# A change to a kernel

A Trainium2 kernel in Tile. Each change is traced through the code before it is run; then its result is given, and at the end why.

## The reference

~~~python
import numpy as np
import jax
import jax.numpy as jnp
def _softmax(x, axis=-1):
    return jax.nn.softmax(x, axis=axis)
def _gelu(x):
    return jax.nn.gelu(x, approximate=True)
def _silu(x):
    return jax.nn.silu(x)
def _sigmoid(x):
    return jax.nn.sigmoid(x)
def _layernorm(x, axis=-1, eps=1e-5):
    m = jnp.mean(x, axis=axis, keepdims=True)
    v = jnp.var(x, axis=axis, keepdims=True)
    return (x - m) / jnp.sqrt(v + eps)
def _scatter_add(tgt, idx, src, axis=0):
    return tgt.at[idx].add(src)
def _segment_sum(src, seg, n):
    return jax.ops.segment_sum(src, seg, n)
kernel_name = 'mk_adj_resnorm_d2_adj_128_08a8eb'
def setup_inputs(seed: int = 0):
    np.random.seed(seed)
    _w = jnp.asarray
    def _rec_inputs():
        import jax
        import jax.numpy as jnp
        _gk = jax.random.key(seed)
        x = -0.000929 + 1 * jax.random.normal(jax.random.fold_in(_gk, 1), (2708, 128), jnp.float32)
        _w = (1.0 + jnp.arange(2708, dtype=jnp.float32)) ** -0.5
        _w = _w / _w.mean()
        _pij = jnp.clip(0.00590842 * _w[:, None] * _w[None, :], 0.0, 1.0)
        _a = jax.random.uniform(jax.random.fold_in(_gk, 2), (2708, 2708)) < _pij
        _af = _a.astype(jnp.float32)
        adj = _af
        return x, adj
    x, adj = _rec_inputs()
    def _L0_gnn_setup():
        import jax, jax.numpy as jnp
        import numpy as np
        N, D = (8192, 128)
        EDGE_PROB = 0.005
        COS_EPS = 1e-08
        key = jax.random.key(seed)
        kx, ka = jax.random.split(key)
        x = jax.random.normal(kx, (N, D), dtype=jnp.float32)
        adj = (jax.random.uniform(ka, (N, N)) < EDGE_PROB).astype(jnp.float32)
        return {'t': jnp.float32(0.0), 'x': x, 'adj': adj, 'alpha': jnp.float32(0.5), 'beta': jnp.float32(1.0)}
    _L0_gnn_all = _L0_gnn_setup()
    _L0_gnn_in = {k: v for k, v in _L0_gnn_all.items() if k in ('t', 'alpha', 'beta', )}
    del _L0_gnn_all
    def _L1_gnn_setup():
        import jax, jax.numpy as jnp
        import numpy as np
        N_NODE = 4096
        N_FEA_IN = 128
        N_FEA_OUT = 128
        key = jax.random.key(seed)
        k_x, k_a, k_w, k_att = jax.random.split(key, 4)
        stdv_w = 1.0 / np.sqrt(N_FEA_OUT)
        stdv_a = 1.0 / np.sqrt(2 * N_FEA_OUT)
        X = jax.random.normal(k_x, (N_NODE, N_FEA_IN), dtype=jnp.float32)
        A = jax.random.uniform(k_a, (N_NODE, N_NODE), dtype=jnp.float32)
        W = jax.random.uniform(k_w, (N_FEA_IN, N_FEA_OUT), minval=-stdv_w, maxval=stdv_w, dtype=jnp.float32)
        a = jax.random.uniform(k_att, (1, 2 * N_FEA_OUT), minval=-stdv_a, maxval=stdv_a, dtype=jnp.float32)
        return {'X': X, 'A': A, 'W': W, 'a': a}
    _L1_gnn_all = _L1_gnn_setup()
    _L1_gnn_in = {k: v for k, v in _L1_gnn_all.items() if k in ('W', 'a', )}
    del _L1_gnn_all
    return {
        "x": x,
        "adj": adj,
        "L0_gnn_t": _L0_gnn_in["t"],
        "L0_gnn_alpha": _L0_gnn_in["alpha"],
        "L0_gnn_beta": _L0_gnn_in["beta"],
        "L1_gnn_W": _L1_gnn_in["W"],
        "L1_gnn_a": _L1_gnn_in["a"],
    }
def reference(x, adj, L0_gnn_t, L0_gnn_alpha, L0_gnn_beta, L1_gnn_W, L1_gnn_a):
    import jax
    import jax.numpy as jnp
    def _L0_gnn_ref(t, x, adj, alpha, beta):
        import jax, jax.numpy as jnp
        import numpy as np
        N, D = (8192, 128)
        EDGE_PROB = 0.005
        COS_EPS = 1e-08
        deg = jnp.clip(adj.sum(axis=1), 1.0)
        dis = deg ** (-0.5)
        adj_norm = dis[:, None] * adj * dis[None, :]
        diffusion = adj_norm @ x - x
        norms = jnp.maximum(jnp.linalg.norm(x, axis=-1), COS_EPS)
        sim = x @ x.T / (norms[:, None] * norms[None, :])
        attn = jax.nn.softmax(beta * sim * adj, axis=1)
        attn = jax.lax.stop_gradient(attn)
        return diffusion + jax.nn.sigmoid(alpha) * (attn @ x - x)
    def _L1_gnn_ref(X, A, W, a):
        import jax, jax.numpy as jnp
        import numpy as np
        N_NODE = 4096
        N_FEA_IN = 128
        N_FEA_OUT = 128
        XW = jnp.matmul(X, W)
        f = W.shape[1]
        s_col = jnp.matmul(XW, a[0, :f])
        s_row = jnp.matmul(XW, a[0, f:])
        Z1 = jax.nn.leaky_relu(s_row[:, None] + s_col[None, :], negative_slope=0.01)
        den = jnp.exp(Z1)
        num = jnp.matmul(A, den)
        att = jnp.where(num != 0, den / jnp.where(num != 0, num, 1.0), 0.0)
        H = jnp.matmul(A, jnp.matmul(att, XW))
        return H
    x = _layernorm(x + _L0_gnn_ref(L0_gnn_t, x, adj, L0_gnn_alpha, L0_gnn_beta), axis=-1)
    x = _layernorm(x + _L1_gnn_ref(x, adj, L1_gnn_W, L1_gnn_a), axis=-1)
    return x
_drawn_inputs = setup_inputs
def setup_inputs(seed=0):
    import zlib
    import numpy as np
    out = dict(_drawn_inputs(seed))
    spreads = {}
    factors = {}
    for name, (base, spread) in spreads.items():
        noise = np.random.default_rng([zlib.crc32(name.encode()), seed]).standard_normal(out[name].shape)
        drawn = base * np.exp(spread * noise) if base else spread * noise
        out[name] = jnp.asarray(drawn.astype(out[name].dtype))
    for name, factor in factors.items():
        out[name] = (out[name] * factor).astype(out[name].dtype)
    return out
~~~

## The kernel

This version passes the check below. Parts that the changes do not touch are left out, as marked.

~~~python
from contextlib import ExitStack
import concourse.bass as bass
import concourse.tile as tile
from concourse import mybir
from concourse.bass import ts
from concourse.masks import make_identity
from concourse._compat import with_exitstack
F32 = mybir.dt.float32
AF = mybir.ActivationFunctionType
ALU = mybir.AluOpType
AX = mybir.AxisListType
PSUM = bass.MemoryType.PSUM
P = 128
N = 2708
D = 128
NB = (N + P - 1) // P
NP = NB * P
LAST = N - (NB - 1) * P
SW = 512
NS = (N + SW - 1) // SW
LN_EPS = 1e-5
LEAK = 0.01
FAR = -1e30
# ... lines 24 to 30 stand in the diff
LIMIT = 16.0
STEEP = 30.0
@with_exitstack
def grouped(
    ctx: ExitStack,
    tc: tile.TileContext,
    x: bass.AP,
    adj: bass.AP,
    adj_t: bass.AP,
    alpha: bass.AP,
    beta: bass.AP,
    w: bass.AP,
    a_t: bass.AP,
    xw_d: bass.AP,
    g_d: bass.AP,
    out: bass.AP,
):
    nc = tc.nc
    def pool(name, bufs=1, space=None, side="left", stack=ctx):
        kw = {"space": space} if space else {}
        return stack.enter_context(
            tc.tile_pool(name=name, bufs=bufs, side=side, reuse_waits="tile", **kw)
# ... lines 53 to 55 left out
    def width(s):
        return min(SW, N - s * SW)
# ... lines 58 to 70 left out
    ident = const.tile([P, P], F32, name="ident")
    make_identity(nc, ident)
# ... lines 73 to 78 left out
    a_sb = const.tile([P, 2], F32, name="a_sb")
    nc.scalar.dma_start(a_sb, a_t)
    beta_sb = const.tile([P, 1], F32, name="beta_sb")
    nc.scalar.dma_start(beta_sb, beta.to_broadcast([P, 1]))
    gentle = const.tile([P, 1], F32, name="gentle")
    nc.vector.tensor_scalar(gentle, beta_sb, STEEP, -STEEP, ALU.min, ALU.max)
    sig = const.tile([P, 1], F32, name="sig")
    nc.scalar.dma_start(sig, alpha.to_broadcast([P, 1]))
    nc.scalar.activation(sig, sig, AF.Exp, scale=-1.0)
    nc.vector.tensor_scalar(sig, sig, 1.0, None, ALU.add)
    nc.vector.reciprocal(sig, sig)
    wa_bc = const.tile([P, 2, P], F32, name="wa_bc")
    def counted(name, pattern, base, step, size):
        t = const.tile([P, size], F32, name=name)
        nc.gpsimd.iota(
            t, pattern, base=base, channel_multiplier=step,
# ... lines 95 to 101 stand in the diff
    nc.vector.tensor_scalar(pad, node, N - 0.5, 1e6, ALU.is_gt, ALU.mult)
    from_n = const.tile([P, NB], F32, name="from_n")
    nc.vector.tensor_scalar(from_n, node, float(-N), None, ALU.add)
    after_node = const.tile([P, 2], F32, name="after_node")
    nc.vector.tensor_scalar(after_node, node[:, 0:2], 1.0, None, ALU.add)
    after = const.tile([P, P], F32, name="after")
    nc.gpsimd.affine_select(
        out=after, in_=ones, compare_op=ALU.is_gt, fill=0.0, base=0,
        pattern=[[1, P]], channel_multiplier=-1,
    )
    going = const.tile([P, NG, NB], F32, name="going")
    nc.gpsimd.memset(going, 1.0)
    nc.gpsimd.memset(going[:, :, 0], 0.0)
    row0, row1, rest, head = (
        const.tile([P, 1], F32, name=n) for n in ("row0", "row1", "rest", "head")
    )
    nc.vector.tensor_scalar(row0, node[:, 0:1], 0.0, None, ALU.is_equal)
    nc.vector.tensor_scalar(row1, node[:, 0:1], 1.0, None, ALU.is_equal)
    nc.vector.tensor_scalar(rest, node[:, 0:1], 1.5, None, ALU.is_gt)
    nc.vector.tensor_scalar(head, node[:, 0:1], 1.5, None, ALU.is_lt)
    four = const.tile([P, 32], F32, name="four")
    nc.vector.tensor_reduce(four, ident.rearrange("p (q g) -> p g q", q=4), AX.X, ALU.add)
    floor = const.tile([P, 1], F32, name="floor")
    nc.vector.tensor_scalar(floor, node[:, 0:1], 1.0, 0.25, ALU.is_equal, ALU.mult)
    for q in range(1, 4):
        at = small.tile([P, 1], F32, tag="at", name="at")
        nc.vector.tensor_scalar(
            at, node[:, 0:1], 32.0 * q + 1, 0.25, ALU.is_equal, ALU.mult
        )
        nc.vector.tensor_tensor(floor, floor, at, ALU.add)
# ... lines 132 to 134 left out
    cnt = const.tile([P, NS, 2, 2], F32, name="cnt")
# ... lines 136 to 138 left out
    def pinned(engine, op, *args, **kwargs):
        with ExitStack() as e:
            if engine in latest:
                e.enter_context(tc.issue_after(latest[engine].ins))
            latest[engine] = op(*args, **kwargs)
    strict = []
    def mm(op, *args, **kwargs):
        if strict:
            pinned("PE", op, *args, **kwargs)
        else:
            op(*args, **kwargs)
    def dve(op, *args, **kwargs):
        if strict:
            pinned("DVE", getattr(nc.vector, op), *args, **kwargs)
        else:
            getattr(nc.vector, op)(*args, **kwargs)
    def over(t, m, n):
        return t.unsqueeze(2).to_broadcast([P, m, n])
    def along(t, m, n):
        return t.unsqueeze(1).to_broadcast([P, m, n])
    def to_rows(acc, v, nb, ps):
        t = lp.tile([P, SW], F32, tag="to_rows", name="tr_sb", bufs=2)
        if v < nb * P:
            nc.gpsimd.memset(t[:, v : nb * P], 0.0)
        nc.scalar.copy(t[:, :v], acc[:, :v])
        rows = ps.tile([P, SW // P, P], F32, tag="tp", name="tr_ps")
        for b in range(nb):
            mm(nc.tensor.transpose, rows[:, b, :], t[:, ts(b, P)], ident)
        return rows
    def layernorm_stats(h, nb):
# ... lines 169 to 174 left out
        nc.scalar.activation(rstd[:, :nb], mv[:, :nb, 1], AF.Sqrt, bias=eps)
        dve("reciprocal", rstd[:, :nb], rstd[:, :nb])
        return mv, rstd
    def normalized(dst, h, mv, rstd, b, r=P):
        dve(
            "tensor_scalar", dst[:r], h[:r, b, :], mv[:r, b, 0:1], rstd[:r, b : b + 1],
            ALU.subtract, ALU.mult,
# ... lines 182 to 184 left out
    def load_strip(s, pl, pieces=2):
        v = width(s)
        t = pl.tile([P, NB, v if s == NS - 1 else SW], F32, tag="strip", name=f"strip{s}")
        src = adj_t[:, s * SW : s * SW + v].rearrange("(b p) i -> p b i", p=P)
        for k in range(pieces):
            h0, h1 = NB * k // pieces, NB * (k + 1) // pieces
            nc.sync.dma_start(t[:, h0:h1, :v], src[:, h0:h1, :])
# ... lines 192 to 199 left out
    with ExitStack() as es:
# ... lines 201 to 209 left out
        ss = small.tile([P, NB], F32, tag="ss", name="ss", bufs=1)
        strips[order[0]] = load_strip(order[0], strip_a, 4)
        for b0, b1 in parts:
            xs, r = x_sb[:, b0:b1, :], ss[:, b0:b1]
            nc.vector.tensor_tensor(xn[:, b0:b1, :], xs, xs, ALU.mult)
            nc.vector.tensor_reduce(r, xn[:, b0:b1, :], AX.X, ALU.add)
# ... lines 216 to 218 left out
            nc.vector.tensor_tensor(
                xn[:, b0:b1, :], xs, r.unsqueeze(2).to_broadcast([P, b1 - b0, D]), ALU.mult
            )
        for s in range(NS):
            nb = blocks(s)
            tp = ps_tp.tile([P, SW // P, P], F32, tag="tp", name="xn_ps")
            for b in range(nb):
                nc.tensor.transpose(tp[:, b, :], xn[:, s * 4 + b, :], ident)
# ... lines 227 to 230 left out
        def degree(ib):
            z = pn.tile([P, NB * P], F32, tag="row", name="row")
            nc.sync.dma_start(z[:, :N], adj[ts(ib, P), :])
            nc.scalar.activation(
                z[:, :N], z[:, :N], AF.Copy, accum_out=deg[:, ib : ib + 1]
            )
        def attended(s, acc, total):
            v, nb = width(s), blocks(s)
            sums = ps_tp.tile([P, SW // P, P], F32, tag="tp", name="sums")
            for b in range(nb):
                nc.tensor.matmul(
                    sums[:, b, 0:1], total[:, ts(b, P)], ones[:, 0:1], start=True, stop=True
# ... lines 243 to 246 left out
            rows = to_rows(acc, v, nb, ps_tp)
            for b in range(nb):
                ib = s * 4 + b
                r = att[:, ib, :]
                nc.vector.scalar_tensor_tensor(
                    r, rows[:, b, :], rsum[:, b : b + 1], r, ALU.mult, ALU.add
                )
        wt_ps = ps_mm.tile([P, SW], F32, tag="mm", name="wt_ps")
        nc.tensor.transpose(wt_ps[:, :P], w_sb, ident)
        w_t = pa.tile([P, D], F32, name="w_t")
        nc.scalar.copy(w_t, wt_ps[:, :P])
        wa_ps = ps_mm.tile([P, SW], F32, tag="mm", name="wa_ps")
# ... lines 259 to 261 left out
        nc.vector.tensor_copy(wa_bc, wa.unsqueeze(2).to_broadcast([P, 2, P]))
        nc.vector.tensor_tensor(wa, wa, wa, ALU.mult)
        spread_ps = ps_mm.tile([P, SW], F32, tag="mm", name="spread_ps")
# ... lines 265 to 268 left out
        nc.vector.tensor_scalar(up, node[:, 0:2], 0.5, None, ALU.add)
        nc.vector.tensor_scalar(down, node[:, 0:2], -1.0, Q - 0.5, ALU.mult, ALU.add)
        nc.scalar.activation(up, up, AF.Ln)
        nc.scalar.activation(down, down, AF.Ln)
        nc.scalar.activation(spread, spread_ps[:, 0:1], AF.Sqrt)
        nc.vector.tensor_tensor(up, up, down, ALU.subtract)
        nc.vector.tensor_scalar(spread, spread, 0.55, None, ALU.mult)
        nc.vector.tensor_scalar(theta, up, spread, None, ALU.mult)
        for b, far, op in ((0, -100.0, ALU.is_lt), (1, 100.0, ALU.is_gt)):
# ... lines 278 to 280 left out
            nc.vector.tensor_tensor(
                theta[:, b : b + 1], theta[:, b : b + 1], edge, ALU.add
# ... lines 283 to 286 left out
        for n, s in enumerate(order):
            v, nb = width(s), blocks(s)
            st = strips[s]
            if n + 1 < NS:
# ... lines 291 to 294 left out
            total = lp.tile([P, SW], F32, tag="total", name="total", bufs=2)
# ... lines 296 to 298 left out
            for jb in range(NB):
                sim = ps_mm.tile([P, SW], F32, tag="mm", name="sim")
                nc.tensor.matmul(
                    sim[:, :v], xn_t[:, ts(jb, P)], xn_t[:, s * SW : s * SW + v],
# ... lines 303 to 309 left out
                nc.scalar.activation(p_t[:, :v], z[:, :v], AF.Exp, bias=shift)
# ... lines 311 to 315 left out
                nc.gpsimd.tensor_tensor(
                    total[:r, :v], total[:r, :v], p_t[:r, :v], ALU.add
# ... lines 318 to 321 left out
                if jb % 5 == 4 and todo:
                    degree(todo.pop(0))
                if n == NS - 1 and jb == 11:
# ... lines 325 to 328 left out
                if n == NS - 1 and jb in (15, 18, 20, 21):
# ... lines 330 to 332 left out
                    nc.vector.tensor_tensor(
                        xs, xs,
                        dis[:, b0:scaled].unsqueeze(2).to_broadcast([P, scaled - b0, D]),
# ... lines 336 to 356 left out
    def total_early(kb):
        a = nat.tile([P, KEPT * SW], F32, tag="nat", name="nat")
        nc.gpsimd.dma_start(a, adj_t[ts(kb, P), : KEPT * SW])
        for q in range(4):
            mm(
# ... lines 362 to 364 left out
                tile_position=(0, 32 * q), skip_group_check=True,
            )
    def total_kept(kb):
        for q in range(NS - KEPT):
            s = KEPT + q
            mm(
# ... lines 371 to 373 left out
                tile_position=(0, 32 * q), skip_group_check=True,
            )
    def tally(s, src, lim, op, k):
        for h in range(2):
            junk = work2.tile([P, SW], F32, tag="junk", name="junk")
            dve(
                "tensor_scalar", junk[:, : width(s)], src[:, : width(s)], lim[:, h : h + 1], 0.0, op,
                ALU.add, accum_out=cnt[:, s, k, h : h + 1],
# ... lines 382 to 384 left out
    def fill(pattern):
        for c in pattern:
            f, kb = (kept if c == "k" else others).pop(0)
            f(kb)
    nxt_b = late.tile([P, Q], F32, name="nxt_b")
    def spread_out(t, n):
        ps = ps_acc.tile([P, SW], F32, tag="acc", name="spread_ps")
        for c in range(n):
            mm(
                nc.tensor.matmul, ps[:, ts(c, P)], t[:, c : c + 1].to_broadcast([P, P]),
                ident, start=True, stop=True,
            )
        return ps
    def reached(ct_ps):
        nxt = small.tile([P, 2], F32, tag="nxt", name="nxt")
        for h in range(2):
            more = work2.tile([P, SW], F32, tag="junk", name="more")[:, :Q]
            dve("tensor_scalar", more, ct_ps[:, :Q], ct[:, h : h + 1], None, ALU.subtract)
            dve(
                "scalar_tensor_tensor", more, ct_ps[:, Q:], ct[:, 2 + h : 3 + h], more,
                ALU.subtract, ALU.max,
            )
            fits = work2.tile([P, SW], F32, tag="junk", name="fits")[:, :Q]
            dve(
                "tensor_scalar", fits, more, G + 0.5, 0.0, ALU.is_lt, ALU.add,
# ... lines 410 to 415 left out
    for s in range(NS):
        v, nb = width(s), blocks(s)
        if 2 <= s + 1 < NS - 1:
# ... lines 419 to 431 left out
        if s == NS - 1:
            strict.append(s)
        rows = to_rows(acc, v, nb, ps_tp)
        h = work2.tile([P, SW // P, D], F32, tag="h", name="h")
        for b in range(nb):
            ib = s * 4 + b
            dve(
                "scalar_tensor_tensor", h[:, b, :], rows[:, b, :], dis[:, ib : ib + 1], att[:, ib, :],
                ALU.mult, ALU.add,
# ... lines 441 to 446 left out
        if strict:
            fill("ekkk")
        tp = ps_tp.tile([P, SW // P, P], F32, tag="tp", name="x1_ps")
        for b in range(nb):
            mm(nc.tensor.transpose, tp[:, b, :], x1[:, s * 4 + b, :], ident)
# ... lines 452 to 457 left out
        for k, lim, op in ((1, ntheta, ALU.is_ge), (0, theta, ALU.is_le)):
            pb = ps_mm.tile([P, SW], F32, tag="mm", name="sb_ps")
            mm(
# ... lines 461 to 464 left out
            pbs.append(pb)
        if strict:
            dve("tensor_reduce", ct, cnt.rearrange("p s k h -> p (k h) s"), AX.X, ALU.add)
            fill("k")
            ct_ps = spread_out(ct, 4)
            fill("k")
        nc.scalar.activation(sr_b[:, cols], pbs[0][:, :wide], AF.Copy, scale=1.0 - LEAK)
        for pb, dst in zip(pbs, (sr_p, sc_p)):
            for b in range(nb):
                ib = s * 4 + b
                junk = work2.tile([P, P], F32, tag="picked", name="picked", bufs=2)
                dve(
                    "scalar_tensor_tensor", junk, pb[:, ts(b, P)], 1.0, ident, ALU.mult,
# ... lines 478 to 481 left out
        nc.scalar.activation(e2_p[:, mine], low[:, mine], AF.Exp, scale=LEAK)
# ... lines 483 to 486 left out
        pn = ps_mm.tile([P, SW // P, D], F32, tag="mm", name="xw_ps")
        for b in range(nb):
            mm(
                nc.tensor.matmul, pn[:, b, :], x1_t[:, ts(b, P)], w_sb,
# ... lines 491 to 493 left out
        if strict:
            nc.scalar.copy(xw[:, :nb, :], pn[:, :nb, :])
# ... lines 496 to 505 left out
    fill("kekkekkekkekkk")
# ... lines 507 to 512 left out
    tmp = pool("tmp", side="right", stack=sort)
    ps_x = pool("ps_x", 2, PSUM, stack=sort)
    e1_p = tab.tile([P, NB], F32, name="e1_p")
    nc.scalar.activation(e1_p, low, AF.Exp)
    vk = tmp.tile([P, NB], F32, name="vk")
    dve("scalar_tensor_tensor", vk, sr_p, -1.0, pad, ALU.mult, ALU.add)
    vj = tmp.tile([P, NB], F32, name="vj")
    dve("tensor_tensor", vj, sc_p, pad, ALU.add)
    back = tab.tile([P, NB], F32, name="back")
    dve("tensor_tensor", back, live, e2_p, ALU.mult)
    ons = {"k": (3, None), "j": (2, None)}
    for name, (m, _) in ons.items():
        t = tmp.tile([P, m, NB, 32], F32, name=name + "_ons")
        nc.gpsimd.memset(t[:, :, :, NG:], 0.0)
        ons[name] = t
    ends = tmp.tile([P, NG], F32, name="ends")
    dve("tensor_copy", ends[:, 0:1], nxt_b[:, 0:1])
    for g in range(1, NG):
        junk = tmp.tile([P, Q], F32, tag="more", name="junk")
        dve(
# ... lines 533 to 539 stand in the diff
            "tensor_scalar", hit, ends, after_node[:, h : h + 1], theta[:, h : h + 1],
            ALU.is_equal, ALU.mult,
        )
        mm(
            nc.tensor.matmul, thr_ps[:, :NG], ones, hit, start=(h == 0), stop=(h == 1)
        )
    fill("kkk")
    thr = tmp.tile([P, NG + 1], F32, name="thr")
    nc.gpsimd.memset(thr[:, 0:1], -1e9)
    dve("tensor_copy", thr[:, 1:], thr_ps[:, :NG])
    def beyond(name, v):
        gt = tmp.tile([P, NG + 1, NB], F32, name=name + "_gt")
        dve("tensor_tensor", gt, along(v, NG + 1, NB), over(thr, NG + 1, NB), ALU.is_gt)
        return gt
    def grouped_by(name, gt):
        hot = tmp.tile([P, NG, NB], F32, name=name + "_hot")
        dve("tensor_tensor", hot, gt[:, :NG, :], gt[:, 1:, :], ALU.subtract)
        run = tmp.tile([P, NG, NB], F32, name=name + "_run")
        dve(
            "tensor_tensor_scan",
            run.rearrange("p g b -> p (g b)"), going.rearrange("p g b -> p (g b)"),
            hot.rearrange("p g b -> p (g b)"), 0.0, ALU.mult, ALU.add,
        )
        of = tab.tile([P, NG], F32, name=name + "_of")
        dve("tensor_copy", of, run[:, :, NB - 1])
        ahead = ps_x.tile([P, SW], F32, tag="ahead", name="ahead", bufs=2)
        mm(nc.tensor.matmul, ahead[:, :NG], after, of, start=True, stop=True)
# ... lines 567 to 580 stand in the diff
            dve(
                "tensor_tensor", onp, over(at[:, b0:b1], b1 - b0, P),
                along(col, b1 - b0, P), ALU.is_equal,
            )
            halves += [onp[:, b, :] for b in range(b1 - b0)]
        return halves
    def valued(name, k, hot, val):
        for b in range(NB):
# ... lines 589 to 621 stand in the diff
        return idx
    k_gt = beyond("k", vk)
    k_hot, k_run, k_ahead, k_of = grouped_by("k", k_gt)
    valued("k", 1, k_hot, e1_p)
    valued("k", 2, k_hot, e2_p)
# ... lines 627 to 638 stand in the diff
            out=ring[g % RING][P - G :, :],
            out_offset=None,
            in_=adj_t[:, :],
            in_offset=bass.IndirectOffsetOnAxis(ap=k_no[:G, g : g + 1], axis=0),
            bounds_check=NP - 1,
            oob_is_err=False,
        )
    def gather_xw(g):
        nc.gpsimd.indirect_dma_start(
            out=xws[:, g, :],
            out_offset=None,
            in_=xw_d[:, :],
            in_offset=bass.IndirectOffsetOnAxis(ap=j_no[:, g : g + 1], axis=0),
            bounds_check=NP - 1,
            oob_is_err=False,
        )
    j_onp = placed("j", j_hot, j_run, j_ahead)
    carried = tmp.tile([P, 2, SW], F32, name="carried")
    for r0, r1, k, c in ((0, P, 0, early), (0, 64, 1, SW), (64, 96, 1, width(NS - 1))):
        dve(
            "tensor_scalar", carried[r0:r1, k, :c], tot[r0:r1, k, :c], floor[r0:r1], None,
            ALU.max,
        )
    l0.close()
    main = ExitStack()
    ring_p = pool("ring", stack=l1)
    xws = ring_p.tile([P, NG, D], F32, name="xws")
    ring = [ring_p.tile([P, N], F32, name=f"ring{k}") for k in range(RING)]
    for q in range(4):
        nc.sync.dma_start(
            ring[0][:2, q * early : (q + 1) * early],
            carried[32 * q : 32 * q + 2, 0, :early],
        )
    for q in range(NS - KEPT):
        s = KEPT + q
        nc.sync.dma_start(
# ... lines 675 to 687 stand in the diff
    g_s = tab.tile([P, NG], F32, name="g_s")
    nc.scalar.activation(g_s, c_s, AF.Exp)
    j_no = rows_of_table("j", j_tab, P)
    nc_s = tab.tile([P, NG], F32, name="nc_s")
# ... lines 692 to 698 stand in the diff
    dve("tensor_scalar", g_r[:NG], g_ps[:NG, :P], LIMIT, -LIMIT, ALU.min, ALU.max)
    nc.scalar.activation(g_r[:NG], g_r[:NG], AF.Exp, scale=1.0 - LEAK)
    nc.sync.dma_start(g_d, g_r[:NG, 2:])
    sort.close()
    flow = pool("flow", stack=main)
    m_p = pool("m_p", side="right", stack=l1)
    tails = flow.tile([P, NG, N - TAIL], F32, name="tails")
    ps_num = pool("ps_num", 3, PSUM, stack=l1)
# ... lines 707 to 813 stand in the diff
    mt = turn.tile([P, NB * P], F32, tag="t", name="mt")
    nc.gpsimd.memset(mt[:, N:], 0.0)
    for s, i0, i1 in strips_m:
        eng = nc.vector.tensor_copy if s % 2 else nc.scalar.copy
        eng(mt[:, i0:i1], accs[s][:, : i1 - i0])
    def rows_of(t, b0, n):
        rows = ps_num.tile([P, SW // P, P], F32, tag="num", name="rows")
        for b in range(n):
            nc.tensor.transpose(rows[:, b, :], t[:, ts(b, P)], ident)
        return rows
    for b0 in range(0, NB, 4):
        n = min(4, NB - b0)
        rows = rows_of(mt[:, b0 * P :], b0, n)
        nc.vector.tensor_tensor(
            m_sb[:, b0 : b0 + n, :], rows[:, :n, :], over(back[:, b0 : b0 + n], n, D), ALU.mult
# ... lines 829 to 832 left out
    lens_ps = ps_num.tile([P, SW], F32, tag="num", name="lens_ps")
    nc.tensor.matmul(lens_ps[:, : 2 * NG], ones, lens, start=True, stop=True)
    no = tab.tile([P, 4], F32, name="no")
    nc.vector.tensor_reduce(no[:, 0:1], lens_ps[:, : 2 * NG], AX.X, ALU.max)
    nc.vector.tensor_scalar(no[:, 0:1], no[:, 0:1], G + 0.5, None, ALU.is_gt)
    nc.vector.tensor_reduce(no[:, 1:2], lens_ps[:, NG : 2 * NG], AX.X, ALU.add)
    nc.vector.tensor_scalar(no[:, 1:2], no[:, 1:2], float(N), None, ALU.not_equal)
    wild = tab.tile([P, 3], F32, name="wild")
    for k, src in enumerate((sr_p, sc_p)):
        nc.vector.tensor_reduce(
            wild[:, k : k + 1], src, AX.X, ALU.max, apply_absolute_value=True
        )
    nc.vector.tensor_scalar(wild[:, 2:3], beta_sb, LIMIT / STEEP, None, ALU.mult)
    nc.vector.tensor_reduce(
        no[:, 2:3], wild, AX.X, ALU.max, apply_absolute_value=True
    )
    nc.vector.tensor_scalar(no[:, 2:3], no[:, 2:3], LIMIT, None, ALU.is_gt)
    nc.vector.tensor_reduce(no[:, 3:4], no[:, :3], AX.X, ALU.add)
    no_ps = ps_num.tile([P, SW], F32, tag="num", name="no_ps")
# ... lines 852 to 856 left out
    def rows_at(kb, n, p0, p1):
        return adj_t[kb * P : (kb + n) * P, p0:p1].rearrange("(b p) i -> p b i", p=P)
    last = hp.tile([P, NB, N - TAIL], F32, name="last")
    nc.gpsimd.dma_start(last, rows_at(0, NB, TAIL, N))
    for p0, p1 in PARTS:
        w_ = p1 - p0
        hs = [(h, h + min(SW, w_ - h)) for h in range(0, w_, SW)]
        hacc = [ps_m.tile([P, SW], F32, tag="m", name="h_acc") for _ in hs]
        step = 2048 // w_
        for kb in range(0, NB, step) if p0 < TAIL else (0,):
            n = min(step, NB - kb)
            if p0 < TAIL:
                a = ring[k % RING][:, : n * w_].rearrange("p (b i) -> p b i", b=n)
                k += 1
                nc.sync.dma_start(a, rows_at(kb, n, p0, p1))
            else:
                a, n = last, NB
            for b in range(n):
                for acc, (h0, h1) in zip(hacc, hs):
# ... lines 876 to 880 left out
        ib = p0 // P
# ... lines 882 to 884 left out
        for acc, (h0, h1) in zip(hacc, hs):
            nc.scalar.copy(ht[:, h0:h1], acc[:, : h1 - h0])
        hh = hp.tile([P, 8, D], F32, tag="hh", name="hh")
        for b0 in range(0, nb, 4):
            n = min(4, nb - b0)
            rows = rows_of(ht[:, b0 * P :], b0, n)
            nc.vector.tensor_tensor(
                hh[:, b0 : b0 + n, :], rows[:, :n, :], x1[:, ib + b0 : ib + b0 + n, :], ALU.add
# ... lines 893 to 896 left out
        full = min(nb, N // P - ib)
        nc.scalar.dma_start(
            out[p0 : p0 + full * P, :].rearrange("(b p) d -> p b d", p=P), hh[:, :full, :]
        )
        if full < nb:
            nc.scalar.dma_start(out[p0 + full * P : N, :], hh[:LAST, full, :])
# ... lines 903 to 916 left out
):
    nc = tc.nc
    const = ctx.enter_context(tc.tile_pool(name="const", bufs=1))
    work = ctx.enter_context(tc.tile_pool(name="work", bufs=2))
    small = ctx.enter_context(tc.tile_pool(name="small", bufs=4))
    strip_a = ctx.enter_context(tc.tile_pool(name="strip_a", bufs=1))
    ps_mm = ctx.enter_context(tc.tile_pool(name="ps_mm", bufs=3, space=PSUM))
    ps_acc = ctx.enter_context(tc.tile_pool(name="ps_acc", bufs=2, space=PSUM))
    ps_tp = ctx.enter_context(tc.tile_pool(name="ps_tp", bufs=3, space=PSUM))
    def width(s):
        return min(SW, N - s * SW)
# ... lines 928 to 931 left out
    ident = const.tile([P, P], F32, name="ident")
    make_identity(nc, ident)
# ... lines 934 to 940 left out
    nc.scalar.dma_start(beta_sb, beta.to_broadcast([P, 1]))
    sig = const.tile([P, 1], F32, name="sig")
    nc.scalar.dma_start(sig, alpha.to_broadcast([P, 1]))
    nc.scalar.activation(sig, sig, AF.Exp, scale=-1.0)
    nc.vector.tensor_scalar(sig, sig, 1.0, None, ALU.add)
    nc.vector.reciprocal(sig, sig)
    a_bc = const.tile([P, 2, P], F32, name="a_bc")
    nc.vector.tensor_copy(a_bc, a_sb.unsqueeze(2).to_broadcast([P, 2, P]))
    att = const.tile([P, NB, D], F32, tag="att_den", name="att", bufs=2)
# ... lines 950 to 954 left out
    def strip(s):
        if s not in strips:
# ... lines 957 to 962 left out
            src = adj_t[:, s * SW : s * SW + v].rearrange("(b p) i -> p b i", p=P)
            h = NB // 2
            nc.sync.dma_start(t[:, :h, :v], src[:, :h, :])
            nc.sync.dma_start(t[:, h:, :v], src[:, h:, :])
            strips[s] = t
        return strips[s]
    def to_rows(acc, v, nb):
        t = work.tile([P, SW], F32, tag="to_rows", name="tr_sb")
        if v < nb * P:
            nc.gpsimd.memset(t[:, v : nb * P], 0.0)
        nc.scalar.copy(t[:, :v], acc[:, :v])
        rows = ps_tp.tile([P, SW // P, P], F32, tag="tp", name="tr_ps")
        for b in range(nb):
            nc.tensor.transpose(rows[:, b, :], t[:, ts(b, P)], ident)
        return rows
    def layernorm_stats(h, nb):
# ... lines 979 to 984 left out
        nc.scalar.activation(rstd[:, :nb], mv[:, :nb, 1], AF.Sqrt, bias=eps)
# ... lines 986 to 989 left out
    with tc.tile_pool(name="pa", bufs=1) as pa, tc.tile_pool(
        name="pz", bufs=3
    ) as pz, tc.tile_pool(name="pt", bufs=2) as pt:
# ... lines 993 to 996 left out
        nc.vector.tensor_reduce(ss, xn, AX.X, ALU.add)
# ... lines 998 to 1000 left out
        nc.vector.tensor_tensor(
            xn, x_sb, ss.unsqueeze(2).to_broadcast([P, NB, D]), ALU.mult
        )
        for s in range(NS):
            nb = blocks(s)
            tp = ps_tp.tile([P, SW // P, P], F32, tag="tp", name="xn_ps")
            for b in range(nb):
                nc.tensor.transpose(tp[:, b, :], xn[:, s * 4 + b, :], ident)
# ... lines 1009 to 1012 left out
        for pr in range(NB // 2):
            p_t = pt.tile([P, NB, 2 * P], F32, tag="pT", name="p_t")
            rsum = small.tile([P, 2], F32, tag="rsum", name="rsum")
            for t in range(2):
                ib = 2 * pr + t
                z = pz.tile([P, NP], F32, tag="z", name="z")
                nc.sync.dma_start(z[:, :N], adj[ts(ib, P), :])
                nc.gpsimd.memset(z[:, N:], 0.0)
                nc.scalar.activation(
                    z[:, :N], z[:, :N], AF.Copy, accum_out=deg[:, ib : ib + 1]
                )
                for s in range(NS):
                    v = width(s)
                    sim = ps_mm.tile([P, SW], F32, tag="mm", name="sim")
                    nc.tensor.matmul(
                        sim[:, :v],
                        xn_t[:, ts(ib, P)],
# ... lines 1030 to 1038 left out
                nc.vector.tensor_reduce(nmax, z[:, :N], AX.X, ALU.max, negate=True)
                nc.scalar.activation(
                    z[:, :N], z[:, :N], AF.Exp, bias=nmax, accum_out=rsum[:, t : t + 1]
                )
                for g in range(NS):
                    nb = blocks(g)
                    tp = ps_tp.tile([P, SW // P, P], F32, tag="tp", name="p_ps")
                    for b in range(nb):
                        nc.tensor.transpose(
                            tp[:, b, :], z[:, ts(g * 4 + b, P)], ident
                        )
                    to = p_t[:, g * 4 : g * 4 + nb, ts(t, P)]
                    if g % 2:
                        nc.vector.tensor_copy(to, tp[:, :nb, :])
                    else:
                        nc.scalar.copy(to, tp[:, :nb, :])
# ... lines 1055 to 1063 left out
            rows = to_rows(acc, 2 * P, 2)
            nc.vector.reciprocal(rsum, rsum)
            for t in range(2):
                ib = 2 * pr + t
                r = att[:, ib, :]
                nc.vector.scalar_tensor_tensor(
                    r, rows[:, t, :], rsum[:, t : t + 1], x_sb[:, ib, :],
                    ALU.mult, ALU.subtract,
# ... lines 1072 to 1078 left out
    nc.vector.tensor_tensor(
        x_sb, x_sb, dis.unsqueeze(2).to_broadcast([P, NB, D]), ALU.mult
    )
    strip_pools.append(ctx.enter_context(tc.tile_pool(name="strip_b", bufs=1)))
    late = ctx.enter_context(tc.tile_pool(name="late", bufs=1))
    work2 = ctx.enter_context(tc.tile_pool(name="work2", bufs=2))
# ... lines 1085 to 1094 left out
    for s in range(NS):
# ... lines 1096 to 1106 left out
        rows = to_rows(acc, v, nb)
# ... lines 1108 to 1130 left out
        pw = ps_mm.tile([P, SW], F32, tag="mm", name="xwt_ps")
# ... lines 1132 to 1134 left out
        pn = ps_mm.tile([P, SW // P, D], F32, tag="mm", name="xw_ps")
# ... lines 1136 to 1140 left out
        pp = ps_mm.tile([P, SW // P, 2], F32, tag="mm", name="s_ps")
# ... lines 1142 to 1151 left out
            pb = ps_mm.tile([P, SW], F32, tag="mm", name="sb_ps")
# ... lines 1153 to 1190 left out
    accs = {}
    def weigh(s, jb, r):
        v, nb = width(s), blocks(s)
        if jb == 0:
            accs[s] = ps_acc.tile([P, SW], F32, tag="acc", name="m_acc")
        nc.tensor.matmul(
            accs[s][:, :v], xw[:, jb, :], r, start=(jb == 0), stop=(jb == NB - 1)
        )
        if jb == NB - 1:
            rows = to_rows(accs.pop(s), v, nb)
            nc.vector.tensor_copy(m_sb[:, s * 4 : s * 4 + nb, :], rows[:, :nb, :])
    den = den_columns(0)
    waiting = None
    for n, (s, jb) in enumerate(units):
# ... lines 1205 to 1208 left out
        num = ps_mm.tile([P, SW], F32, tag="mm", name="num")
# ... lines 1210 to 1219 left out
        if waiting is not None:
            weigh(*waiting)
        waiting = (s, jb, ratio(num, s, jb))
    weigh(*waiting)
    for s in range(NS):
# ... lines 1225 to 1235 left out
        rows = to_rows(acc, v, nb)
# ... lines 1237 to 1254 left out
def kernel(x, adj, L0_gnn_t, L0_gnn_alpha, L0_gnn_beta, L1_gnn_W, L1_gnn_a):
# ... lines 1256 to 1271 left out
    args = [
        nc.dram_tensor(n, a.shape, mybir.dt.from_np(a.dtype), kind="ExternalInput").ap()
# ... lines 1274 to 1276 left out
    g_d = nc.dram_tensor("g_d", (NG, G), F32, kind="Internal").ap()
# ... lines 1278 to 1284 left out
~~~

## The check

Each version is built for the chip and then run in the instruction-level simulator with its race detector on. The run must end, and the outputs must be finite and agree with the reference within bounds. A version can fail by a data race, a semaphore race, a deadlock, NaN or inf, wrong values, a read of memory that it has not written, or a refusal by the build. The simulator fills memory that was never written with NaN and refuses most reads of bytes that still belong to an earlier tile. Tile gives a tile its slot at its first write; tiles of one tag take their slots in the order in which the code first writes them, while other ready work may be reordered; a deadlock over slots is found when the kernel is built.

## Change 1, to the kernel above

~~~diff
--- before.py
+++ after.py
@@ -24,7 +24,8 @@
 G = 126
 NG = 24
 Q = 256
-RING = 5
+RING = 4
+LAG = 3
 TAIL = (NS - 1) * SW
 PARTS = ((0, 1024), (1024, 2048), (2048, TAIL), (TAIL, N))
 KEPT = 3
@@ -95,7 +96,7 @@
             allow_small_or_imprecise_dtypes=True,
         )
         return t
-    col = counted("col", [[1, P]], 0, 0, P)
+    col = counted("col", [[1, P]], -1, 0, P)
     bound_no = counted("bound_no", [[1, Q]], 1, 0, Q)
     node = counted("node", [[P, NB]], 0, 1, NB)
     pad = const.tile([P, NB], F32, name="pad")
@@ -533,7 +534,7 @@
             "scalar_tensor_tensor", junk, bound_no, ends[:, g - 1 : g], nxt_b,
             ALU.is_equal, ALU.mult, accum_out=ends[:, g : g + 1],
         )
-    thr_ps = ps_x.tile([P, SW], F32, tag="x", name="thr_ps")
+    thr_ps = ps_x.tile([P, SW], F32, tag="x", name="thr_ps", bufs=2)
     for h in range(2):
         hit = tmp.tile([P, NG], F32, tag=f"hit{h}", name="hit")
         dve(
@@ -567,14 +568,14 @@
         return hot, run, ahead, of
     def placed(name, hot, run, ahead):
         dve(
-            "tensor_tensor", ons[name][:, 0, :, :NG], hot.rearrange("p g b -> p b g"),
-            over(from_n, NB, NG), ALU.mult,
+            "tensor_tensor", ons[name][:, 0, :, :NG].rearrange("p b g -> p g b"), hot,
+            along(from_n, NG, NB), ALU.mult,
         )
         dve("tensor_tensor", run, run, over(ahead[:, :NG], NG, NB), ALU.add)
-        dve("tensor_tensor", run, run, hot, ALU.mult)
+        own = tmp.tile([P, NB, NG], F32, tag="own", name=name + "_own")
+        dve("tensor_tensor", own.rearrange("p b g -> p g b"), run, hot, ALU.mult)
         at = tmp.tile([P, NB], F32, name=name + "_at")
-        dve("tensor_reduce", at, run.rearrange("p g b -> p b g"), AX.X, ALU.add)
-        dve("tensor_scalar", at, at, 1.0, None, ALU.add)
+        dve("tensor_reduce", at, own, AX.X, ALU.add)
         halves = []
         for b0, b1 in ((0, 12), (12, NB)):
             onp = tmp.tile([P, b1 - b0, P], F32, tag=f"onp{b0}", name=f"{name}_onp{b0}")
@@ -589,33 +590,31 @@
             nc.scalar.activation(
                 ons[name][:, k, b, :NG], hot[:, :, b], AF.Identity, scale=val[:, b : b + 1]
             )
-    tables = {
-        name: (
-            ps_x.tile([P, SW], F32, tag="x", name=name + "_tps"),
-            tmp.tile([P, 3, P], F32, name=name + "_t"),
-            ps_x.tile([P, SW], F32, tag="sel", name=name + "_sel", bufs=2),
-        )
-        for name in "kj"
-    }
-    def table(name, onp, v0, v1, p0=0):
-        ps, t, sel = tables[name]
-        for v in range(v0, v1):
-            for b in range(NB):
+    def table(name, onp, values, ps, p0=0, between=""):
+        t = tmp.tile([P, len(values), P], F32, name=f"{name}_t{values[0]}")
+        for bs in (range(12), range(12, NB)):
+            for b in bs:
                 q = b % 4
-                mm(
-                    nc.tensor.matmul, ps[32 * q : 32 * q + 32, ts(v, P)],
-                    ons[name][:, v, b, :], onp[b], start=(b < 4), stop=(b + 4 >= NB),
-                    tile_position=(0, 32 * q), skip_group_check=True,
-                )
-        nc.scalar.copy(
-            t[:, v0:v1, :].rearrange("p v n -> p (v n)"), ps[:, v0 * P : v1 * P]
-        )
-        for v in range(v0, v1):
+                for v, o in zip(values, ps):
+                    mm(
+                        nc.tensor.matmul, o[32 * q : 32 * q + 32, :],
+                        ons[name][:, v, b, :], onp[b], start=(b < 4), stop=(b + 4 >= NB),
+                        tile_position=(0, 32 * q), skip_group_check=True,
+                    )
+        for n, o in enumerate(ps):
+            nc.scalar.copy(t[:, n, :], o)
+        fill(between)
+        sel = ps_x.tile([P, SW], F32, tag="sel", name=name + "_sel", bufs=2)
+        for n in range(len(values)):
             mm(
-                nc.tensor.matmul, sel[: P - p0, ts(v, NG)], t[:, v, p0:], four[:, :NG],
+                nc.tensor.matmul, sel[: P - p0, ts(n, NG)], t[:, n, p0:], four[:, :NG],
                 start=True, stop=True,
             )
-        return sel[:, : 3 * NG].rearrange("p (v n) -> p v n", n=NG)
+        return sel[:, : len(values) * NG].rearrange("p (v n) -> p v n", n=NG), t
+    def banks(*tags):
+        return [
+            ps_x.tile([P, SW], F32, tag=tag, name="tab_ps", bufs=2)[:, :P] for tag in tags
+        ]
     def rows_of_table(name, o, n):
         idx = tab.tile([P, NG], mybir.dt.uint32, name=name + "_no")
         dve("tensor_scalar", idx[:n], o[:n, 0, :], float(N), None, ALU.add)
@@ -627,12 +626,11 @@
     fill("ekkekkee")
     j_gt = beyond("j", vj)
     k_onp = placed("k", k_hot, k_run, k_ahead)
-    k_tab = table("k", k_onp, 0, 1, P - G)
+    k_tab, _ = table("k", k_onp, [0], banks("x"), P - G)
     j_hot, j_run, j_ahead, j_of = grouped_by("j", j_gt)
     k_no = rows_of_table("k", k_tab, G)
     valued("j", 1, j_hot, sc_p)
-    table("k", k_onp, 1, 3)
-    fill("eee")
+    k_tab, _ = table("k", k_onp, [1, 2], banks("x", "ahead"), between="eee")
     assert not kept and not others, (len(kept), len(others))
     def gather(g):
         nc.gpsimd.indirect_dma_start(
@@ -675,13 +673,13 @@
             ring[0][:2, s * SW : s * SW + width(s)],
             carried[32 * q : 32 * q + 2, 1, : width(s)],
         )
-    for g in range(RING):
+    for g in range(2):
         gather(g)
     kt = tab.tile([P, 2, NG], F32, name="kt")
-    dve("tensor_scalar", kt[:, 0, :], k_tab[:, 1, :], row0, None, ALU.add)
-    dve("tensor_scalar", kt[:, 1, :], k_tab[:, 2, :], row1, None, ALU.subtract)
+    dve("tensor_scalar", kt[:, 0, :], k_tab[:, 0, :], row0, None, ALU.add)
+    dve("tensor_scalar", kt[:, 1, :], k_tab[:, 1, :], row1, None, ALU.subtract)
     e1_s, e2_s = kt[:, 0, :], kt[:, 1, :]
-    j_tab = table("j", j_onp, 0, 2)
+    j_tab, j_t = table("j", j_onp, [0, 1], banks("x", "ahead"))
     c_s = tab.tile([P, NG], F32, name="c_s")
     dve("tensor_scalar", c_s, j_tab[:, 1, :], LIMIT, -LIMIT, ALU.min, ALU.max)
     dve("tensor_scalar", c_s, c_s, 1.0 - LEAK, None, ALU.mult)
@@ -692,7 +690,7 @@
     dve("tensor_scalar", nc_s, c_s, -1.0, None, ALU.mult)
     g_ps = ps_x.tile([P, SW], F32, tag="ahead", name="g_ps", bufs=2)
     mm(
-        nc.tensor.matmul, g_ps[:NG, :P], four[:, :NG], tables["j"][1][:, 1, :],
+        nc.tensor.matmul, g_ps[:NG, :P], four[:, :NG], j_t[:, 1, :],
         start=True, stop=True,
     )
     g_r = tmp.tile([P, P], F32, name="g_r")
@@ -707,107 +705,96 @@
     ps_m = pool("ps_m", 5, PSUM, stack=l1)
     m_sb = m_p.tile([P, NB, D], F32, name="m_sb")
     wt = m_p.tile([P, NG, P], F32, name="wt")
-    g_b = m_p.tile([P, NG, G], F32, name="g_b")
-    def weights(gs, g0, src):
-        for g in gs:
-            dve(
-                "tensor_scalar", wt[:, g, 2:], src[:, g - g0, :], e1_s[:, g : g + 1],
-                e2_s[:, g : g + 1], ALU.mult, ALU.subtract,
-            )
-        rows = wt[:, gs[0] : gs[-1] + 1, 2:]
-        dve("tensor_scalar", rows, rows, 0.0, None, ALU.max)
+    def weights(g, src):
+        pinned(
+            "ACT", nc.scalar.activation, wt[:, g, P - G :], src, AF.Relu,
+            bias=wt[:, g, 1:2], scale=e1_s[:, g : g + 1],
+        )
     gb_ps = ps_num.tile([P, SW], F32, tag="num", name="gb")
     gb = gb_ps[:, : 4 * G].rearrange("p (a b) -> p a b", b=G)
     for g in range(4):
         mm(
             nc.tensor.matmul, gb[:, g, :], g_s[:, g : g + 1].to_broadcast([P, P]),
-            ident[:, 2:], start=True, stop=True,
+            ident[:, P - G :], start=True, stop=True,
         )
     dve("tensor_copy", wt[:, :, 0], e1_s)
     dve("tensor_scalar", wt[:, :, 1], e2_s, -1.0, None, ALU.mult)
-    weights(range(1), 0, gb)
-    weights(range(1, 4), 0, gb)
+    for g in range(4):
+        weights(g, gb[:, g, :])
+        gather_xw(g)
+    for g in range(2, RING):
+        gather(g)
     nc.sync.dma_start(
-        g_b[:, 4:, :], g_d[4:, :].unsqueeze(0).to_broadcast([P, NG - 4, G])
+        wt[:, 4:, P - G :], g_d[4:, :].unsqueeze(0).to_broadcast([P, NG - 4, G])
     )
     strips_m = [(s, s * SW, s * SW + width(s)) for s in range(NS)]
     accs = [ps_m.tile([P, SW], F32, tag="m", name="m_acc") for _ in range(NS - 1)]
     half = 3 * SW
-    logs, nums = {}, {}
-    def log_of(g, i0, i1):
-        return tails[:, g, :] if i0 == TAIL else logs[g][:, i0:i1]
+    parts_m = ((0, half), (half, N))
+    qs = {}
     def multiply(g, s, i0, i1):
-        num = nums[g, s] = ps_num.tile([P, SW], F32, tag="num", name="num")
+        num = ps_num.tile([P, SW], F32, tag="num", name="num")
         mm(
             nc.tensor.matmul, num[:, : i1 - i0], wt[:, g, :], ring[g % RING][:, i0:i1],
             start=True, stop=True,
         )
-    def carry(g, s, i0, i1):
+        dve("tensor_copy", qs[g][:, i0:i1], num[:, : i1 - i0])
+    def carry(g, i0, i1):
         if g + 1 < NG:
-            dve(
-                "tensor_copy", ring[(g + 1) % RING][:2, i0:i1], nums[g, s][:2, : i1 - i0]
-            )
-    def log(g, s, i0, i1):
-        num = nums.pop((g, s))
-        pinned(
-            "ACT", nc.scalar.activation, log_of(g, i0, i1), num[:, : i1 - i0], AF.Ln,
-            bias=head, scale=rest,
-        )
+            dve("tensor_copy", ring[(g + 1) % RING][:2, i0:i1], qs[g][:2, i0:i1])
+    def log(g, i0, i1):
+        t = qs[g][:, i0:i1]
+        pinned("ACT", nc.scalar.activation, t, t, AF.Ln, bias=head, scale=rest)
     def divide(g, i0, i1):
-        t = log_of(g, i0, i1)
+        t = qs[g][:, i0:i1]
         dve(
             "scalar_tensor_tensor", t, sr_b[:, i0:i1], nc_s[:, g : g + 1], t,
             ALU.max, ALU.subtract,
         )
-        pinned("ACT", nc.scalar.activation, t, t, AF.Exp, bias=c_s[:, g : g + 1])
+    def power(g, i0, i1):
+        pinned(
+            "ACT", nc.scalar.activation, quotient(g, i0, i1), qs[g][:, i0:i1], AF.Exp,
+            bias=c_s[:, g : g + 1],
+        )
+    def quotient(g, i0, i1):
+        return tails[:, g, :] if i0 == TAIL else qs[g][:, i0:i1]
     def weigh(g, s, i0, i1):
         mm(
-            nc.tensor.matmul, accs[s][:, : i1 - i0], xws[:, g, :], log_of(g, i0, i1),
+            nc.tensor.matmul, accs[s][:, : i1 - i0], xws[:, g, :], quotient(g, i0, i1),
             start=(g == 0), stop=(g == NG - 1),
         )
-    ready = []
-    def some(n):
-        for _ in range(min(n, len(ready))):
-            weigh(*ready.pop(0))
-    gather_xw(0)
-    gather_xw(1)
-    pairs = [range(1)] + [range(g, min(NG, g + 2)) for g in range(1, NG, 2)]
-    work = [[(g, *m) for g in pair for m in strips_m] for pair in pairs]
-    for n, pair in enumerate(pairs):
-        for g in pair:
-            logs[g] = flow.tile([P, TAIL], F32, tag="q", name="q", bufs=4)
-        for k, item in enumerate(work[n]):
-            if n == 0 or k > 2:
-                multiply(*item)
-                carry(*item)
-            log(*item)
-            if k in (5, 9):
-                some(1)
-            if item[1] == NS - 1:
-                if item[0] + RING < NG:
-                    gather(item[0] + RING)
-                if item[0] + 2 < NG:
-                    gather_xw(item[0] + 2)
-        ahead = work[n + 1][:3] if n + 1 < len(work) else []
-        new = [item[0] for item in work[n + 1][::NS] if item[0] > 3] if ahead else []
-        if new:
-            weights(new, 0, g_b)
-        for item in ahead:
-            multiply(*item)
-        some(len(ready))
-        for g in pair:
-            divide(g, 0, half)
-            divide(g, half, TAIL)
-            divide(g, TAIL, N)
-        for item in ahead:
-            carry(*item)
-        ready = [item for item in work[n] if item[1] < NS - 1]
-        if ahead:
-            some(4)
-    accs.append(ps_num.tile([P, SW], F32, tag="num", name="m_tail"))
-    some(len(ready))
-    for g in range(NG):
-        weigh(g, *strips_m[-1])
+    def weigh_tails(gs):
+        for g in gs:
+            weigh(g, *strips_m[-1])
+    for step in range(NG + LAG):
+        g, before, first = step, step - 1, step - LAG
+        if g < NG:
+            qs[g] = flow.tile([P, N], F32, tag="q", name="q", bufs=LAG + 2)
+        for s, item in enumerate(strips_m):
+            if g < NG:
+                multiply(g, *item)
+                if item[2] == half or s == NS - 1:
+                    carry(g, *parts_m[s // 3])
+            if 0 <= before < NG and s in (1, 3):
+                divide(before, *parts_m[s // 2])
+            if first >= 0 and s < NS - 1:
+                weigh(first, *item)
+        if g < NG:
+            for i0, i1 in parts_m:
+                log(g, i0, i1)
+            if 4 <= g + LAG < NG:
+                weights(g + LAG, wt[:, g + LAG, P - G :])
+            if g + RING < NG:
+                gather(g + RING)
+            if g + 4 < NG:
+                gather_xw(g + 4)
+        if 0 <= before < NG:
+            for i0, i1 in (parts_m[0], (half, TAIL), (TAIL, N)):
+                power(before, i0, i1)
+        if step == NG:
+            accs.append(ps_num.tile([P, SW], F32, tag="num", name="m_tail"))
+            weigh_tails(range(4))
+    weigh_tails(range(4, NG))
     strict.clear()
     main.close()
     turn = pool("turn", stack=l1)
~~~

### Trace

1. The diff, hunk by hunk.
 - Constants: `RING` 5→4, new `LAG = 3`.
 - `col` now starts at -1.
 - `thr_ps` gets an explicit `bufs=2` in tag "x".
 - `placed`: transposed output view, new tile `own`, and the `+1` on `at` is gone.
 - `tables` is replaced by `table(..., values, ps)` and `banks`, over tags "x", "ahead" and "sel".
 - Call sites: the k table is built in two calls, and `fill("eee")` moves inside one of them.
 - Early gathers drop to 2, the `kt` indices shift, and j uses `j_t`.
 - Main loop: `g_b` is removed, `weights` moves to ACT, `qs` tiles are [P, N], and the pipeline lags by 3.

2. `col` and `at`. The old match was rank+1 == n. The new one is rank == n-1, so n = rank+1 still holds. A padding node with `hot` all zero has `at` = 0 and hits n = 1, where the old `at` = 1 hit n = 1. The printed code uses `col` only in `placed`; unprinted lines cannot be checked.

3. `placed` shapes. The output `ons[...,0,:,:NG]` viewed "p g b" is [P,24,22]; `hot` is [P,24,22]; `along(from_n, NG, NB)` broadcasts over g. The product is the same as before. `own` is [P,22,24], filled through its "p g b" view, and reducing X sums over g into [P,22]. `run` is no longer masked in place. Is it read later? `k_run` and `j_run` go only to `placed`. `own` has one slot, and the k reduction precedes j's first write.

4. PSUM in `table`. Each value has its own bank. For one bank, q = 0 sees b = 0 (start), 4, ..., 20 (stop, 24≥22); q = 2 sees b = 2, ..., 18 (stop, 22≥22). One group per quadrant per bank is open, so a `first_mm` clear, which the Trainium skill gives as bank × written quadrants, cannot hit another open group. All 128 rows are written: four tiles of 32 columns, whose columns from NG up are set by the `memset` on `ons`.

5. Slots in `ps_x`: three tags of two give 6 banks, as before.
 - "x": thr, k0, k12, j. k12 needs thr, read by `tensor_copy thr` earlier.
 - "ahead": k_ahead, j_ahead, k12, j, g_ps. k12 needs k_ahead, read in `placed("k")` earlier. The j bank needs j_ahead or k12: j_ahead is read in `placed("j")` and k12 by the copies in the second k table, both before `table("j")`.
 - "sel": k0, k12, j. The j tile needs k0, whose reader `rows_of_table("k")` is earlier.
 Every release precedes its demand in code order, so no cycle appears.

6. Indices. The first `k_tab` has one value at 0, rows 2 onward, matching `o[:n, 0, :]` with n = 126. The second holds e1 at 0 and e2 at 1, and `kt` reads 0 and 1. For j, value 1 is `sc_p`, read as `j_tab[:, 1, :]` and `j_t[:, 1, :]`. `k_onp` is still intact, since `placed("j")` comes after the second k table. The fill letters are the same in number and precede the assert.

7. `weights`. Old: max(e1·g − e2, 0). New: Relu(scale e1, bias `wt[:, g, 1:2]`). Who writes that bias? `dve("tensor_scalar", wt[:, :, 1], e2_s, -1.0, ...)` stands before the loop. For g ≥ 4 the source is `wt[:, 4:, P-G:]`, loaded by DMA from `g_d`, then transformed in place. `4 <= g + LAG < NG` covers 4 (step 1) to 23 (step 20), each once and each three steps before its `multiply`; 0 to 3 come from `gb`. Columns 0 and 1 are outside the DMA's destination. ACT may read PSUM, so `gb` is a legal source.

8. First trips. Step 0: `multiply(0,s)` copies each PSUM bank to `qs[0]`. At s = 2, i1 = 1536 = `half`, so `carry(0, 0, 1536)`; at s = 5, `carry(0, 1536, 2708)`. Both read written columns of `qs[0]` and write rows 0 and 1 of `ring[1]`. `log(0)` follows both carries, so the carried rows are still raw. Step 1: `multiply(1)` reads `ring[1]`, whose other rows came from `gather(1)`; divide(0) at s = 1 and 3 covers 0 to 2708; then power(0) in three pieces, the last into `tails[:, 0, :]`. Rows 0 and 1 become Ln(1) = 0 as before.

9. Middle trip, step 10. `qs[10]` is the sixth tile counting from `qs[5]`, so it takes the slot of `qs[5]`, last read by `weigh(5)` at step 8. `multiply(10)` reads `ring[2]`, gathered at step 6 after `multiply(6)`. `carry(10)` writes `ring[3]` rows 0 and 1; that buffer's last reader was `multiply(7)`. `weigh(7)` uses `qs[7]`, powered at step 8, and `xws[7]`, gathered at step 3.

10. Could the pinned orders deadlock? PE, DVE and ACT are each pinned in code order, and every producer in steps 8 and 9 stands earlier in the code than its consumer. The "num" tiles of `multiply` need only the DVE copy right behind each matmul, since `carry` now reads `qs`. All waits point backwards.

11. Last trips. Step 23 ends the multiplies. Step 24 divides and powers 23, then takes a "num" bank for `m_tail` after every num copy, and weighs tails 0 to 3 (start at 0). Steps 25 and 26 weigh 22 and 23; `range(27)` ends there. Tails 4 to 23 follow, with stop at 23. Each of the five `accs` gets start at 0 and stop at 23. Banks: 5 + 3 = 8.

12. Space. `q`: 4·10240 → 5·10832, +13200 B. Ring −10832, `g_b` −12096. Net −9728 B. `tmp` gains `own` (2112) and loses 512 in tables, about +1600 B beside `l0`; the total with the pools beside it cannot be formed, and the growth is small. The later `ring[k % RING]` needs 2048 columns of 2708; the start of `k` is unprinted.

13. Weighing. No printed line produces a fault. The riskiest new access is the in-place `log` on `qs[g]` beside `carry` of the same rows; it closes because both `carry` calls stand before `log` in the step, on one tracked tile. The residual doubts are the small `tmp` growth and unprinted uses of `col`. The forecast is that the version passes.

Verdict before the run: it passes the check (chance of passing: 82 in 100).

### Result

The version passed the check.

## Why change 1 passed

A near version produced NaN or inf:

~~~text
NonfiniteError: dt.float32@q_3048_set+1536:[[2708, 128], [1, 1172]]_acted has 126 nonfinite elements, 0.0839910409556314%
~~~

From that version to this one (the hunks that bear on the fault; 3 others are left out):

~~~diff
--- before.py
+++ after.py
@@ -591,33 +591,29 @@
                 ons[name][:, k, b, :NG], hot[:, :, b], AF.Identity, scale=val[:, b : b + 1]
             )
-    tables = {
-        name: (
-            ps_x.tile([P, SW], F32, tag="x", name=name + "_tps"),
-            tmp.tile([P, 3, P], F32, name=name + "_t"),
-            ps_x.tile([P, SW], F32, tag="sel", name=name + "_sel", bufs=2),
-        )
-        for name in "kj"
-    }
-    def table(name, onp, v0, v1, p0=0, between=""):
-        ps, t, sel = tables[name]
-        halves = ((v, bs) for bs in (range(12), range(12, NB)) for v in range(v0, v1))
-        for v, bs in halves:
+    def table(name, onp, values, ps, p0=0, between=""):
+        t = tmp.tile([P, len(values), P], F32, name=f"{name}_t{values[0]}")
+        for bs in (range(12), range(12, NB)):
             for b in bs:
                 q = b % 4
-                mm(
-                    nc.tensor.matmul, ps[32 * q : 32 * q + 32, ts(v, P)],
-                    ons[name][:, v, b, :], onp[b], start=(b < 4), stop=(b + 4 >= NB),
-                    tile_position=(0, 32 * q), skip_group_check=True,
-                )
-        nc.scalar.copy(
-            t[:, v0:v1, :].rearrange("p v n -> p (v n)"), ps[:, v0 * P : v1 * P]
-        )
+                for v, o in zip(values, ps):
+                    mm(
+                        nc.tensor.matmul, o[32 * q : 32 * q + 32, :],
+                        ons[name][:, v, b, :], onp[b], start=(b < 4), stop=(b + 4 >= NB),
+                        tile_position=(0, 32 * q), skip_group_check=True,
+                    )
+        for n, o in enumerate(ps):
+            nc.scalar.copy(t[:, n, :], o)
         fill(between)
-        for v in range(v0, v1):
+        sel = ps_x.tile([P, SW], F32, tag="sel", name=name + "_sel", bufs=2)
+        for n in range(len(values)):
             mm(
-                nc.tensor.matmul, sel[: P - p0, ts(v, NG)], t[:, v, p0:], four[:, :NG],
+                nc.tensor.matmul, sel[: P - p0, ts(n, NG)], t[:, n, p0:], four[:, :NG],
                 start=True, stop=True,
             )
-        return sel[:, : 3 * NG].rearrange("p (v n) -> p v n", n=NG)
+        return sel[:, : len(values) * NG].rearrange("p (v n) -> p v n", n=NG), t
+    def banks(*tags):
+        return [
+            ps_x.tile([P, SW], F32, tag=tag, name="tab_ps", bufs=2)[:, :P] for tag in tags
+        ]
     def rows_of_table(name, o, n):
         idx = tab.tile([P, NG], mybir.dt.uint32, name=name + "_no")
@@ -631,9 +627,9 @@
     j_gt = beyond("j", vj)
     k_onp = placed("k", k_hot, k_run, k_ahead)
-    k_tab = table("k", k_onp, 0, 1, P - G)
+    k_tab, _ = table("k", k_onp, [0], banks("x"), P - G)
     j_hot, j_run, j_ahead, j_of = grouped_by("j", j_gt)
     k_no = rows_of_table("k", k_tab, G)
     valued("j", 1, j_hot, sc_p)
-    table("k", k_onp, 1, 3, between="eee")
+    k_tab, _ = table("k", k_onp, [1, 2], banks("x", "ahead"), between="eee")
     assert not kept and not others, (len(kept), len(others))
     def gather(g):
~~~

The rule, from the Trainium skill's PSUM page, is that a matmul with start clears the written-bits of the whole 2 KiB bank in each quadrant it writes. A group still open there then overwrites its partial sum instead of adding.

The new `table` splits the blocks into `range(12)` and `range(12, NB)` and runs the values innermost, block by block, so two values' groups are open together. It stays right because each value has its own bank: `for v, o in zip(values, ps)` over `banks("x", "ahead")`.

The near version had the same split, with v running inside each half, but both values sat in one bank at `ps[32 * q : 32 * q + 32, ts(v, P)]`. In the k table with values 1 and 2, value 2's start at b < 4 cleared value 1's bits. Value 1's first matmul in each quadrant from b = 12 on then overwrote that quadrant's sum over blocks 0 to 11, so e1 was lost for their nodes. The j table would lose its value 0 likewise if it was still called for values 0 and 1; its call in the near version is not printed.

The message reports 126 bad elements out of 128 × 1172, in the second half of a `q` tile after an activation. Likely that is one column's Ln over the 126 rows other than the two carried ones, of a sum left at zero or below by the missing e1. The message does not name the matmuls.

The kernel before the change also shared a bank, but it finished every block of one value before the next start.

On a chip. No chip run of this version is shown, and a pass in the simulator leaves that open.

The trace in hindsight. The forecast was right. Step 4 decided it: "Each value has its own bank", and "a `first_mm` clear ... cannot hit another open group" is exactly the rule that the near version broke. Its stop indices (20 and 18) recount correctly. Step 5 adds that the banks of each tag are free in time.



Step 13 ranked the in-place `log` as the riskiest access, while the bank split in `table` was the place a near version failed. The pass settles the open doubts about `tmp` space in step 12, and the unprinted uses of `col` and the unprinted start of `k` as far as this run exercises them. Those three rested on left-out lines.

To carry over. When a change interleaves accumulation groups that used to run one after another, check that no two groups open at once share a PSUM bank and quadrant, because the second group's start makes the first overwrite its partial sum.
